# A change to a kernel

A Trainium2 kernel in raw Bass. Each change is traced through the code before it is run; then its result is given, and at the end why.

## The inputs

From the reference program:

~~~python
kernel_name = 'mk_seq_postln_d2_jaxref_r8_59ee39'
~~~

The reference program's inputs, by name, type and shape:

~~~text
L0_attn_x: float32 [16, 256, 256]
L0_attn_W_in: float32 [256, 1312]
L0_attn_A_log: float32 [64]
L0_attn_dt_bias: float32 [64]
L0_attn_B_norm_bias: float32 [1, 64]
L0_attn_C_norm_bias: float32 [1, 64]
L0_attn_W_out: float32 [512, 256]
L0_ffn_wq_gate: int32 [704, 256]
L0_ffn_s_gate: float32 [704]
L0_ffn_wq_up: int32 [704, 256]
L0_ffn_s_up: float32 [704]
L0_ffn_wq_down: int32 [256, 704]
L0_ffn_s_down: float32 [256]
L1_attn_w_qkv: float32 [768, 256]
L1_attn_w_swiglu: float32 [2048, 256]
L1_attn_w_out: float32 [256, 1024]
L1_ffn_W_up: float32 [16, 448, 256]
L1_ffn_W_gate: float32 [16, 448, 256]
L1_ffn_W_down: float32 [16, 256, 448]
L1_ffn_gate_inp: float32 [16, 256]
~~~

## The kernel

This version passes the check below. Parts that the changes do not touch are left out, as marked.

~~~python
from contextlib import ExitStack
import numpy as np
import concourse.bass as bass
from concourse import mybir
F32 = mybir.dt.float32
BF16 = mybir.dt.bfloat16
I32 = mybir.dt.int32
U32 = mybir.dt.uint32
ALU = mybir.AluOpType
ACT = mybir.ActivationFunctionType
AX_X = mybir.AxisListType.X
P = 128
T = 256
NT = T // P
D = 256
DC = D // P
DI = 512
H = 64
HD = DI // H
N = 64
REST = 2 * N + 2 * H + N // 2
LV = 7
# ... lines 23 to 26 left out
NE = 16
TOPK = 4
# ... lines 29 to 39 left out
DVE_A, DVE_B = 20, 16
SUFFIX, PREFIX, STRICT, ONES, SHIFT, EDGE, IDENT = range(LV, LV + 7)
MASK0 = LV + 7
def constant_matrices():
    r, c = np.arange(P)[:, None], np.arange(P)[None, :]
    m = np.zeros((P, MASK0 + LV, P), np.float32)
    for k in range(LV):
# ... lines 47 to 50 left out
        m[:, MASK0 + k] = same & ~right_r & right_c
    m[:, SUFFIX] = r > c
    m[:, PREFIX] = r <= c
    m[:, STRICT] = r < c
    m[:, ONES] = 1
    m[:, SHIFT] = r == c + 1
# ... lines 57 to 59 left out
def tile_count(tokens):
    most = (tokens * TOPK + NE * (P - 1) + NE - 1) // P
    return -(-most // UN) * UN
class Signal:
    def __init__(self, sem, per):
        self.sem, self.per = sem, per
    def at(self, s, k=None):
        return s * self.per + (self.per if k is None else k)
# ... lines 68 to 73 left out
        self.eng, self.sem = eng, sem
# ... lines 75 to 77 left out
    def __init__(self, eng, sem, per):
        self.eng, self.sem, self.per, self.k, self.s = eng, sem, per, 0, 0
    def start(self, s):
        self.s, self.k = s, 0
    def go_on(self, s):
        self.s = s
    def step(self, ins):
        self.k += 1
        ins.then_inc(self.sem, 1)
        self.eng.wait_ge(self.sem, self.s * self.per + self.k)
    def end(self):
        assert self.k == self.per, (self.k, self.per)
def spread(ap, axis, n):
    a = ap.unsqueeze(axis)
    shape = list(a.shape)
# ... lines 93 to 100 stand in the diff
    def one_round(i):
        for name in ORDER:
            s = i + SHIFT_OF[name[0]]
            whole, _, k = name.partition(".")
            if whole in pieces and (not isinstance(i, int) or 0 <= s < nseq):
                pieces[whole](s, *([int(k)] if k else []))
    first, end = 3, max(3, nseq - 1)
    for i in range(-1, first):
        one_round(i)
    if end > first:
        with eng.Fori(first, end) as i:
            one_round(i)
    for i in range(end, nseq + 3):
        one_round(i)
def build(nc, ins, out):
    nseq = ins["x"].shape[0] // T
    ntok = nseq * T
# ... lines 118 to 123 left out
    with ExitStack() as whole:
# ... lines 125 to 127 left out
        layers_block(nc, ins, nseq, cap, ident, small, base, meta_dram, x3_dram)
        experts_block(nc, ins, ntok, cap, ntile, ident, small, base, meta_dram, x3_dram, yk_dram)
        combine_block(nc, nseq, x3_dram, yk_dram, out)
SM_P, SM_E, SM_DST, SM_TRI, SM_I = 0, 1, 1 + NE, 1 + NE + NT * TOPK, 1 + NE + NT * TOPK + NE * NE
def small_constants(ntile):
# ... lines 133 to 138 left out
    s[:, SM_TRI:SM_I] = np.tril(np.ones((NE, NE))).reshape(1, -1)
    s[:, SM_I:] = np.arange(ntile)
    return s
def layers_block(nc, ins, nseq, cap, ident, small, base, meta_dram, x3_dram):
    with ExitStack() as ctx:
        def sb(name, shape, dt=F32):
            return ctx.enter_context(nc.sbuf_tensor(name, shape, dt))
        def sig(name, per):
            return Signal(ctx.enter_context(nc.semaphore(name)), per)
        const = sb("const", [P, MASK0 + LV, P])
# ... lines 149 to 159 left out
        dt_bias = sb("dt_bias", [P, H])
        neg_a = sb("neg_a", [P, H])
        bc_bias = sb("bc_bias", [P, 2, N])
# ... lines 163 to 167 left out
        vl = sb("vl", [P, NT, 2 * H])
        eu = sb("eu", [P, NT, 2 * H])
        rec = sb("rec", [P, NT, 2 * H])
        lnw = sb("lnw", [P, NT, H])
        dt = sb("dt", [P, NT, H])
        d_a = sb("d_a", [P, NT, H])
        ld = sb("ld", [P, NT, H])
        q = sb("q", [P, NT, H])
        g = sb("g", [P, NT, H])
        coef = sb("coef", [P, NT, H])
        dtm = sb("dtm", [P, NT])
        power = sb("power", [P, 4])
        dth = sb("dth", [P, NT, N // 2])
        bcn = sb("bcn", [P, NT, 2, N])
        bct = sb("bct", [P, NT, 2, N])
        bcu = sb("bcu", [P, NT, 2, N])
        bcr = sb("bcr", [P, NT, 2, N])
        ssq = sb("ssq", [P, NT, 2])
        ang = sb("ang", [P, NT, 2, N // 2])
        turns = sb("turns", [P, NT, 2, N // 2])
        cs = sb("cs", [P, NT, 2, N // 2])
        cb = sb("cb", [P, NT])
        bcT = sb("bcT", [N, NT, 2, P])
        decay = sb("decay", [P, LV + 1, NT, H])
        masked = sb("masked", [P, NT, LV, P])
        cb_all = sb("cb_all", [P, NT + 1, P])
# ... lines 194 to 212 left out
        sq_b = sb("sq_b", [P, D])
        scales = sb("scales", [P, 2 * NT])
        qk_ss = sb("qk_ss", [P, NT, 2])
        eq = sb("eq", [P, NT, D])
        wv = sb("wv", [P, NT, 2, D])
        den = sb("den", [P, NT, D])
        yc = sb("yc", [P, NT, D])
        x3 = sb("x3", [P, NT, D])
        x3T = sb("x3T", [P, DC, T])
        logits = sb("logits", [P, NT, NE])
        top = sb("top", [P, NT, 8])
        topi = sb("topi", [P, NT, 8], U32)
        topf = sb("topf", [P, NT, TOPK])
        ez = sb("ez", [P, NT, TOPK])
# ... lines 227 to 233 stand in the diff
        dst = sb("dst", [P, NT, TOPK])
        tok = sb("tok", [P, NT])
        meta = sb("meta", [P, NT, TOPK, 4], U32)
        padding = sb("padding", [P, cap // P, 4], U32)
        pa = ctx.enter_context(nc.psum_tensor("pa", [P, 4, 512], F32))
        pb = ctx.enter_context(nc.psum_tensor("pb", [P, 4, 512], F32))
        ident = ident[:, :]
        def mat(k):
            return const[:, k, :]
        loads = [(const[:, :, :], ins["matrices"]), (ident, ins["matrices"][:, IDENT, :]), (small[:, :], ins["small"]),
                 (w_in[:, :, :], ins["w_in"].rearrange("(c p) n -> p c n", p=P)),
                 (dt_bias[:, :], ins["dt_bias"]), (neg_a[:, :], ins["a_log"]),
                 (bc_bias[:, :, :], ins["bc_bias"]),
                 (w_out[:, :, :], ins["w_out"].rearrange("(c p) n -> p c n", p=P))]
# ... lines 248 to 288 left out
        masked_ready = sig("masked_ready", 2 * NT)
        cb_copied = sig("cb_copied", 1)
        xg_ready = sig("xg_ready", 1)
        u_ready = sig("u_ready", LV + 1)
        level_done = sig("level_done", LV + 1)
        v_scaled = sig("v_scaled", LV + 1)
        y_added = sig("y_added", LV + 2)
# ... lines 296 to 307 left out
        dve_a = sig("dve_a", DVE_A)
        x1_transposed = sig("x1_transposed", 1)
        x1T_ready = sig("x1T_ready", 1)
        ffn_projected = sig("ffn_projected", FJ)
        ffn_silu = sig("ffn_silu", FJ)
        ffn_h = sig("ffn_h", FJ)
        ffn_out = sig("ffn_out", 1)
        x2_ready = sig("x2_ready", NT)
        x2n_ready = sig("x2n_ready", NT)
        x2_transposed = sig("x2_transposed", 1)
        x2T_ready = sig("x2T_ready", 1)
        qk_projected = sig("qk_projected", NT)
        v_projected = sig("v_projected", 1)
        qk_ss_ready = sig("qk_ss_ready", NT * 2)
        qk_rms_ready = sig("qk_rms_ready", 1)
# ... lines 323 to 329 stand in the diff
        sw_projected = sig("sw_projected", SJ)
        sw_silu = sig("sw_silu", SJ)
        sw_h = sig("sw_h", SJ)
        sw_out = sig("sw_out", NT)
        x3_ready = sig("x3_ready", NT)
        x3_transposed = sig("x3_transposed", 1)
        x3T_ready = sig("x3T_ready", 1)
        logits_done = sig("logits_done", 1)
        logits_copied = sig("logits_copied", 1)
        gap_ready = sig("gap_ready", 1)
        top_exp = sig("top_exp", 1)
        chosen_ready = sig("chosen_ready", 1)
        counted = sig("counted", 1)
        meta_ready = sig("meta_ready", 1)
        x3_stored = sig("x3_stored", 16)
# ... lines 345 to 348 left out
        def _(sp):
# ... lines 350 to 372 left out
            run_skewed(sp, nseq, {"N0": load_x, "F1": load_rows, "C7": store_x3})
            sp.wait_ge(x3_stored.sem, x3_stored.at(nseq - 1))
        @block.tensor
        def _(pe):
            mm = nc.tensor.matmul
            pe_carrier = Carrier(pe, pe_waited)
            def project(s, first, width, bank, done):
                for t in range(NT):
                    for c in range(DC):
                        last = mm(pa[:, bank + t, 0:width], xT[:, c, t * P:(t + 1) * P],
                                  w_in[:, c, first:first + width], start=c == 0, stop=c == DC - 1)
                    last.then_inc(done.sem, 1)
            def f1(s):
                if isinstance(s, int) and s == 0:
                    pe.wait_ge(setup_loaded.sem, setup_loaded.at(0))
                pe.wait_ge(xT_in.sem, xT_in.at(s))
                if later(s):
                    pe.wait_ge(ynT_ready.sem, ynT_ready.before(s))
                project(s, 2 * DI, REST, 0, rest_projected)
            def f2(s):
                if later(s):
                    pe.wait_ge(norm1[0].sem, norm1[0].before(s))
                project(s, DI, DI, 2, x_projected)
            def f3(s):
                pe.wait_ge(rest_copied.sem, rest_copied.at(s))
                project(s, 0, DI, 0, z_projected)
# ... lines 399 to 411 stand in the diff
                for k in range(LV):
                    mm(pa[:, k // 4, k % 4 * P:(k % 4 + 1) * P], mat(k), d_a[:, :, :].rearrange("p t h -> p (t h)"),
                       start=True, stop=True)
                mm(pa[:, 1, 3 * P:3 * P + H], mat(SUFFIX), d_a[:, 0, :], start=True, stop=True)
                mm(pa[:, 1, 3 * P + H:4 * P], mat(PREFIX), d_a[:, 1, :], start=True, stop=True
                   ).then_inc(decay_sums.sem, 1)
            def a3(s):
                pe.wait_ge(roped.sem, roped.at(s))
                pe.wait_ge(xs_ready.sem, xs_ready.at(s))
                pe_carrier.take()
                for t in range(NT):
                    for m in range(2):
                        last = nc.tensor.transpose(pa[0:N, 3, (2 * t + m) * P:(2 * t + m + 1) * P],
                                                   bcr[:, t, m, :], ident)
                last.then_inc(bc_transposed.sem, 1)
            def a3_late(s):
                pe.wait_ge(bcT_ready.sem, bcT_ready.at(s))
                pe.wait_ge(g_ready.sem, g_ready.at(s))
                for n, (tb, tc) in enumerate(((0, 0), (1, 1), (0, 1))):
                    last = mm(pa[:, 2, n * P:(n + 1) * P], bcT[:, tb, 0, :], bcT[:, tc, 1, :], start=True, stop=True)
                last.then_inc(cb_ready.sem, 1)
            def a4(s, k):
                if k == 0:
                    pe.wait_ge(decay_ready.sem, decay_ready.at(s))
                    pe.wait_ge(masked_ready.sem, masked_ready.at(s, NT))
                    pe.wait_ge(cb_copied.sem, cb_copied.at(s))
                elif k == 2:
                    pe.wait_ge(masked_ready.sem, masked_ready.at(s))
# ... lines 440 to 442 left out
                if k < LV:
                    for t in range(NT):
                        last = mm(pa[:, 2 * (k % 2) + t, :], masked[:, t, k, :], u[:, k % US, t, :],
                                  start=True, stop=True)
                else:
                    last = mm(pa[:, 2 * (k % 2) + 1, :], cb_all[:, 2, :], u[:, k % US, 0, :], start=True, stop=True)
                last.then_inc(level_done.sem, 1)
            def a5(s):
                for t in range(NT):
                    pe.wait_ge(yn_ready.sem, yn_ready.at(s, t + 1))
                    for c in range(DI // P):
                        last = nc.tensor.transpose(pa[:, t, c * P:(c + 1) * P], y[:, t, c * P:(c + 1) * P], ident)
                    last.then_inc(yn_transposed.sem, 1)
            def a6(s):
                for t in range(NT):
                    pe.wait_ge(ynT_ready.sem, ynT_ready.at(s, t + 1))
                    for c in range(DI // P):
                        last = mm(pa[:, 2, t * D:(t + 1) * D], ynT[:, t, c, :], w_out[:, c, :],
# ... lines 461 to 465 left out
            def transposes(rows, ready, done, s, bank=0):
                pe.wait_ge(ready.sem, ready.at(s))
                for c in range(DC):
                    for t in range(NT):
                        last = nc.tensor.transpose(pb[:, bank, c * T + t * P:c * T + (t + 1) * P],
# ... lines 471 to 474 left out
            def b1(s, j):
# ... lines 476 to 480 left out
                for w, weight in enumerate((w_gate, w_up)):
                    for c in range(DC):
                        last = mm(pb[0:rows, 1 + j % 2, w * T:(w + 1) * T], weight[:, c, j * P:j * P + rows],
                                  x1T[:, c, :], start=c == 0, stop=c == DC - 1)
                last.then_inc(ffn_projected.sem, 1)
            def b2(s):
# ... lines 487 to 489 left out
                for t in range(NT):
                    for j in range(FJ):
# ... lines 492 to 494 left out
                        last = mm(pb[:, 3, t * D:(t + 1) * D], hT[0:rows, j, t * P:(t + 1) * P], w_down[0:rows, j, :],
                                  start=j == 0, stop=j == FJ - 1)
                last.then_inc(ffn_out.sem, 1)
            def b3_first(s):
                transposes(x2n, x2n_ready, x2_transposed, s)
            def b3(s):
                pe.wait_ge(x2T_ready.sem, x2T_ready.at(s))
                for t in range(NT):
                    for c in range(DC):
                        last = mm(pb[:, 1 + t, :], x1T[:, c, t * P:(t + 1) * P], w_qkv[:, c, 0:2 * D],
                                  start=c == 0, stop=c == DC - 1)
                    last.then_inc(qk_projected.sem, 1)
                for t in range(NT):
                    for c in range(DC):
# ... lines 509 to 524 stand in the diff
                if j == 0:
                    pe.wait_ge(ycT_ready.sem, ycT_ready.at(s))
                if j >= 2:
                    pe.wait_ge(sw_h.sem, sw_h.at(s, j - 1))
                for w in range(2):
                    for c in range(DC):
                        o = (1 - w) * SH + j * P
                        last = mm(pb[:, 1 + j % 2, w * T:(w + 1) * T], w_sw[:, c, o:o + P], x1T[:, c, :],
                                  start=c == 0, stop=c == DC - 1)
                last.then_inc(sw_projected.sem, 1)
            def b6(s, t):
                for j in range(SJ):
                    if t == 0 and j in (0, SJ - 1):
                        pe.wait_ge(sw_h.sem, sw_h.at(s, SJ if j else SJ - 1))
                    last = mm(pb[:, 3, t * D:(t + 1) * D], hT[:, j, t * P:(t + 1) * P], w_so[:, j, :],
                              start=j == 0, stop=j == SJ - 1)
                last.then_inc(sw_out.sem, 1)
            def c7(s):
                transposes(x3, x3_ready, x3_transposed, s, 3)
            def c7_late(s):
                pe.wait_ge(x3T_ready.sem, x3T_ready.at(s))
                for t in range(NT):
                    for c in range(DC):
                        last = mm(pb[:, 3, t * NE:(t + 1) * NE], x3T[:, c, t * P:(t + 1) * P], w_route[:, c, :],
                                  start=c == 0, stop=c == DC - 1)
# ... lines 550 to 560 stand in the diff
                                  "B3": b3, "B4": b4, "B5T": b5_first, "B5": b5, "B6": b6, "C7": c7, "C7L": c7_late, "C8": c8})
        @block.scalar
        def _(act):
            act_f = nc.scalar.activation
            act.wait_ge(setup_loaded.sem, setup_loaded.at(0))
            act_f(neg_a[:, :], neg_a[:, :], ACT.Exp).then_inc(a_exp.sem, 1)
            def f1(s):
                for t in range(NT):
                    act.wait_ge(rest_projected.sem, rest_projected.at(s, t + 1))
                    act_f(rest[:, t, :], pa[:, t, 0:REST], ACT.Copy).then_inc(rest_copied.sem, 1)
            def f2(s):
                act.wait_ge(v_ready.sem, v_ready.at(s))
                act_f(eu[:, :, :], vl[:, :, :], ACT.Exp).then_inc(eu_ready.sem, 1)
            def f4(s, k):
                if k == 0:
                    act.wait_ge(w_ready.sem, w_ready.at(s))
                    act_f(lnw[:, :, :], vl[:, :, 0:H], ACT.Ln).then_inc(ln_ready.sem, 1)
                if k != 1:
                    return
                for t in range(NT):
                    act.wait_ge(x_projected.sem, x_projected.at(s, t + 1))
                    act_f(xs[:, t, :], pa[:, 2 + t, :], ACT.Silu).then_inc(xs_ready.sem, 1)
            def f3(s):
                for t in range(NT):
                    act.wait_ge(z_projected.sem, z_projected.at(s, t + 1))
                    act_f(zs[:, t, :], pa[:, t, :], ACT.Silu).then_inc(zs_ready.sem, 1)
            def a2(s):
                act.wait_ge(ang_ready.sem, ang_ready.at(s))
                act_f(cs[:, :, :, :], ang[:, :, :, :], ACT.Sin).then_inc(sin_ready.sem, 1)
            def a2_late(s):
                act.wait_ge(decay_sums.sem, decay_sums.at(s))
                act_f(decay[:, :, :, :].rearrange("p k t h -> p (k t h)"),
                      pa[:, 0:2, :].rearrange("p b n -> p (b n)"), ACT.Exp).then_inc(decay_ready.sem, 1)
            def a3(s):
                act.wait_ge(bc_transposed.sem, bc_transposed.at(s))
                act_f(bcT[:, :, :, :].rearrange("n t m l -> n (t m l)"), pa[0:N, 3, :], ACT.Copy
                      ).then_inc(bcT_ready.sem, 1)
            def a3_late(s):
                act.wait_ge(cb_ready.sem, cb_ready.at(s))
                act_f(cb_all[:, :, :].rearrange("p a b -> p (a b)"), pa[:, 2, 0:3 * P], ACT.Copy
                      ).then_inc(cb_copied.sem, 1)
            def a5(s):
# ... lines 603 to 606 left out
                for t in range(NT):
                    act.wait_ge(yn_transposed.sem, yn_transposed.at(s, t + 1))
                    act_f(ynT[:, t, :, :].rearrange("p c l -> p (c l)"), pa[:, t, :], ACT.Copy
# ... lines 610 to 612 left out
            def transposed(done, ready, s, to=x1T, bank=0):
                act.wait_ge(done.sem, done.at(s))
                act_f(to[:, :, :].rearrange("p c t -> p (c t)"), pb[:, bank, :], ACT.Copy).then_inc(ready.sem, 1)
            def b1_first(s):
                transposed(x1_transposed, x1T_ready, s)
            def b1(s, j):
# ... lines 619 to 622 left out
                act_f(sg[0:rows, j % 2, :], pb[0:rows, 1 + j % 2, 0:T], ACT.Silu,
# ... lines 624 to 626 left out
            def b3(s):
                for t in range(NT):
                    act.wait_ge(qk_projected.sem, qk_projected.at(s, t + 1))
                    for m in range(2):
                        act_f(sq_b[:, :], pb[:, 1 + t, m * D:(m + 1) * D], ACT.Square,
# ... lines 632 to 634 left out
                for t in range(NT):
                    act_f(wv[:, t, 0, :], pb[:, 1 + t, D:2 * D], ACT.Exp, scale=qk_ss[:, t, 1:2]
                          ).then_inc(k_exp.sem, 1)
                for t in range(NT):
                    act_f(eq[:, t, :], pb[:, 1 + t, 0:D], ACT.Exp, scale=qk_ss[:, t, 0:1]).then_inc(q_exp.sem, 1)
            def b5_first(s):
                transposed(yc_transposed, ycT_ready, s)
            def b5(s, j):
# ... lines 643 to 645 left out
                act_f(sg[:, j % 2, :], pb[:, 1 + j % 2, 0:T], ACT.Silu).then_inc(sw_silu.sem, 1)
            def c7(s):
                transposed(x3_transposed, x3T_ready, s, x3T, 3)
            def c7_late(s):
                act.wait_ge(logits_done.sem, logits_done.at(s))
                act_f(logits[:, :, :].rearrange("p t e -> p (t e)"), pb[:, 3, 0:NT * NE], ACT.Copy
# ... lines 652 to 655 left out
            run_skewed(act, nseq, {"F1": f1, "F2": f2, "F3": f3, "F4": f4, "A2": a2, "A2L": a2_late, "A3": a3,
                                   "A3L": a3_late, "A5": a5, "B1T": b1_first, "B1": b1, "B3T": b3_first, "B3": b3, "B5T": b5_first,
                                   "B5": b5, "C7": c7, "C7L": c7_late, "C8": c8})
        @block.gpsimd
        def _(pool):
# ... lines 661 to 679 left out
            def f1(s):
                pa_.start(s)
                pool.wait_ge(bc_squares.sem, bc_squares.at(s))
                root_mean(pa_, ssq[:, :, :].rearrange("p t m -> p (t m)"), N, 1e-6).then_inc(bc_rms.sem, 1)
            def a5(s):
# ... lines 685 to 687 left out
            def a6(s):
                deviation(pa_, norm1, mv1, s)
                pa_.end()
            def b2(s):
# ... lines 692 to 697 left out
                nc.gpsimd.tensor_tensor(scales[:, :], scales[:, :], power[:, :], ALU.pow).then_inc(norm2[1].sem, 1)
            def b3(s):
                pool.wait_ge(qk_ss_ready.sem, qk_ss_ready.at(s))
                pb_.step(root_mean(pb_, qk_ss[:, :, :].rearrange("p t m -> p (t m)"), D, RMS_EPS))
                carrier.take()
                nc.gpsimd.tensor_scalar(qk_ss[:, :, 0:1], qk_ss[:, :, 0:1], -1.0, None, ALU.mult
                                        ).then_inc(qk_rms_ready.sem, 1)
            def a2(s):
                pool.wait_ge(g_ready.sem, g_ready.at(s))
                pool.wait_ge(xs_ready.sem, xs_ready.at(s))
                nc.gpsimd.tensor_tensor(heads(xg[:, :, :]), heads(xs[:, :, :]), spread(g[:, :, :], 3, HD), ALU.mult
                                        ).then_inc(xg_ready.sem, 1)
                pool.wait_ge(coef_ready.sem, coef_ready.at(s))
                nc.gpsimd.tensor_tensor(heads(y[:, :, :]), heads(xs[:, :, :]), spread(coef[:, :, :], 3, HD), ALU.mult
# ... lines 712 to 722 stand in the diff
                pool.wait_ge(y_added.sem, y_added.at(s, k + 1))
                nc.gpsimd.tensor_tensor(y[:, first:NT, :], y[:, first:NT, :], v[:, k % 2, first:NT, :], ALU.add
                                        ).then_inc(y_added.sem, 1)
            def b6(s, t):
                if t < NT - 1:
                    return
                deviation(pb_, norm3, mv2, s)
                pb_.end()
            def d8(s):
                if isinstance(s, int) and s == 0:
                    pool.wait_ge(padding_stored.sem, padding_stored.at(0))
                pool.wait_ge(meta_ready.sem, meta_ready.at(s))
                carrier.take()
                for t in range(NT):
                    for j in range(TOPK):
# ... lines 738 to 745 stand in the diff
            vec = nc.vector
            carrier = Carrier(dve, dve_waited)
            ca = Chain(dve, dve_a.sem, DVE_A)
            cb_ = Chain(dve, dve_b.sem, DVE_B)
            dve.wait_ge(setup_loaded.sem, setup_loaded.at(0))
# ... lines 751 to 756 stand in the diff
            for t in range(NT):
                last = vec.tensor_scalar(tok[:, t:t + 1], small[:, SM_P:SM_P + 1], float(t * P), None, ALU.add)
            last.then_inc(setup_done.sem, 1)
            dve.wait_ge(setup_done.sem, setup_done.at(0))
            def b_and_c():
                return rest[:, :, 0:2 * N].rearrange("p t (m n) -> p t m n", n=N)
            def f1(s):
                ca.start(s)
                dve.wait_ge(rest_copied.sem, rest_copied.at(s))
                o = 2 * N
                ca.step(vec.tensor_tensor(vl[:, :, 0:H], rest[:, :, o:o + H], spread(dt_bias[:, :], 1, NT), ALU.add))
                vec.tensor_scalar(vl[:, :, H:2 * H], rest[:, :, o + H:o + 2 * H], -1.0, None, ALU.mult)
                vec.tensor_scalar(vl[:, :, 0:H], vl[:, :, 0:H], 0.0, -9.3, ALU.min, ALU.max).then_inc(v_ready.sem, 1)
                bc = b_and_c()
                ca.step(vec.tensor_tensor(bct[:, :, :, :], bc, bc, ALU.mult))
                vec.tensor_reduce(ssq[:, :, :], bct[:, :, :, :], AX_X, ALU.add).then_inc(bc_squares.sem, 1)
# ... lines 773 to 775 left out
            def f4(s, k):
                if k == 0:
                    dve.wait_ge(bc_rms.sem, bc_rms.at(s))
                    ca.step(vec.tensor_tensor(bcn[:, :, :, :], b_and_c(), spread(ssq[:, :, :], 3, N), ALU.mult))
                    ca.step(vec.tensor_tensor(bcn[:, :, :, :], bcn[:, :, :, :], spread(bc_bias[:, :, :], 1, NT),
                                              ALU.mult))
                    dve.wait_ge(w_ready.sem, w_ready.at(s))
                    vec.tensor_scalar(rec[:, :, 0:H], vl[:, :, 0:H], -1.0, None, ALU.add)
                    ca.step(vec.tensor_copy(rec[:, :, H:2 * H], vl[:, :, H:2 * H]))
# ... lines 785 to 789 left out
                ca.step(vec.tensor_tensor(dt[:, :, :], eu[:, :, 0:H], rec[:, :, 0:H], ALU.mult))
# ... lines 791 to 793 left out
                vec.tensor_tensor(d_a[:, :, :], dt[:, :, :], spread(neg_a[:, :], 1, NT), ALU.mult)
                vec.tensor_tensor(ld[:, :, :], dt[:, :, :], rec[:, :, H:2 * H], ALU.mult)
                ca.step(vec.tensor_reduce(dtm[:, :], dt[:, :, :], AX_X, ALU.add))
                vec.tensor_tensor(q[:, :, :], dt[:, :, :], ld[:, :, :], ALU.subtract)
                for t in range(NT):
                    last = vec.tensor_scalar(dth[:, t, :], rest[:, t, REST - N // 2:REST], dtm[:, t:t + 1], 1.0 / H,
                                             ALU.mult, ALU.mult)
                last.then_inc(steps_ready.sem, 1)
            def a2(s):
                ca.go_on(s)
                dve.wait_ge(shifted.sem, shifted.at(s))
                cum = pa[:, 2, 2 * H:2 * H + N].rearrange("p (t n) -> p t n", t=NT)
# ... lines 806 to 815 left out
                vec.tensor_tensor(g[:, :, :], ld[:, :, :], pa[:, 2, 0:2 * H].rearrange("p (t h) -> p t h", t=NT),
                                  ALU.add).then_inc(g_ready.sem, 1)
                dve.wait_ge(sin_ready.sem, sin_ready.at(s))
                half = N // 2
                def halves(ap):
                    return ap.rearrange("p t m (f n) -> p t (m f) n", n=half)
                vec.tensor_tensor(halves(bct[:, :, :, :]), halves(bcn[:, :, :, :]), spread(cs[:, :, 0, :], 2, 4), ALU.mult)
                ca.step(vec.tensor_tensor(halves(bcu[:, :, :, :]), halves(bcn[:, :, :, :]), spread(cs[:, :, 1, :], 2, 4),
                                          ALU.mult))
                vec.tensor_tensor(bcr[:, :, :, 0:half], bct[:, :, :, 0:half], bcu[:, :, :, half:N], ALU.add)
                vec.tensor_tensor(bcr[:, :, :, half:N], bct[:, :, :, half:N], bcu[:, :, :, 0:half], ALU.subtract
# ... lines 827 to 829 left out
                ca.step(vec.tensor_reduce(cb[:, :], bct[:, :, 0, :], AX_X, ALU.add))
                vec.tensor_tensor(coef[:, :, :], ld[:, :, :], spread(cb[:, :], 2, H), ALU.mult
# ... lines 832 to 835 left out
            def decayed(s, k):
                tiles = NT if k < LV else 1
                if k >= US:
                    dve.wait_ge(level_done.sem, level_done.at(s, k - US + 1))
                vec.tensor_tensor(heads(u[:, k % US, 0:tiles, :]), heads(xg[:, 0:tiles, :]),
                                  spread(decay[:, k, 0:tiles, :], 3, HD), ALU.mult).then_inc(u_ready.sem, 1)
            def a4(s, k):
                first = 0 if k < LV else 1
# ... lines 844 to 847 left out
                vec.tensor_tensor(heads(v[:, k % 2, first:NT, :]), heads(pa[:, b + first:b + NT, :]),
                                  spread(decay[:, k, first:NT, :], 3, HD), ALU.mult).then_inc(v_scaled.sem, 1)
            def a5(s):
# ... lines 851 to 855 left out
            def a6(s):
# ... lines 857 to 859 left out
                ca.step(vec.tensor_tensor(r1[:, :, :], x_row[:, :, :], pa[:, 2, :].rearrange("p (t d) -> p t d", t=NT),
# ... lines 861 to 865 left out
                if isinstance(s, int) and s == 0:
# ... lines 867 to 876 left out
                    vec.tensor_tensor(w_down[:, 0:FJ - 1, :], w_down[:, 0:FJ - 1, :], spread(s_down[:, :], 1, FJ - 1),
# ... lines 878 to 894 left out
            def b1(s, j):
                rows = min(P, FH - j * P)
                dve.wait_ge(ffn_silu.sem, ffn_silu.at(s, j + 1))
                vec.scalar_tensor_tensor(hT[0:rows, j, :], pb[0:rows, 1 + j % 2, T:2 * T], s_gu[0:rows, 1, j:j + 1],
                                         sg[0:rows, j % 2, :], ALU.mult, ALU.mult).then_inc(ffn_h.sem, 1)
            def b2(s):
                cb_.start(s)
                dve.wait_ge(ffn_out.sem, ffn_out.at(s))
                dve.wait_ge(x1_ready.sem, x1_ready.at(s))
                cb_.step(vec.tensor_tensor(r2[:, :, :], pb[:, 3, :].rearrange("p (t d) -> p t d", t=NT), x1[:, :, :],
                                           ALU.add))
                statistics(cb_, r2, st2, mv2, norm2)
            def b2_late(s):
                dve.wait_ge(norm2[1].sem, norm2[1].at(s))
                for o, to, done in ((NT, x2n, x2n_ready), (0, x2, x2_ready)):
                    for t in range(NT):
                        vec.tensor_scalar(to[:, t, :], r2[:, t, :], mv2[:, t, 0:1], scales[:, o + t:o + t + 1],
                                          ALU.subtract, ALU.mult).then_inc(done.sem, 1)
            def b3(s):
                dve.wait_ge(v_projected.sem, v_projected.at(s))
                for t in range(NT):
# ... lines 916 to 930 stand in the diff
                                  ).then_inc(sw_h.sem, 1)
            def b6(s, t):
                if t < NT - 1:
                    return
                dve.wait_ge(sw_out.sem, sw_out.at(s))
                cb_.step(vec.scalar_tensor_tensor(r2[:, :, :], x2[:, :, :], 2.0,
                                                  pb[:, 3, :].rearrange("p (t d) -> p t d", t=NT), ALU.mult, ALU.add))
                if later(s):
                    dve.wait_ge(x3_stored.sem, x3_stored.before(s))
                layer_norm(cb_, s, r2, st2, mv2, norm3, x3, x3_ready)
            def c7_late(s):
                cb_.go_on(s)
                dve.wait_ge(logits_copied.sem, logits_copied.at(s))
                carrier.take()
                for t in range(NT):
                    last = vec.max(top[:, t, :], logits[:, t, :])
                cb_.step(last)
                carrier.take()
                for t in range(NT):
                    vec.max_index(topi[:, t, :], top[:, t, :], logits[:, t, :])
                vec.tensor_tensor(ez[:, :, :], top[:, :, 0:TOPK], top[:, :, 0:1].broadcast_to([P, NT, TOPK]),
                                  ALU.subtract).then_inc(gap_ready.sem, 1)
                dve.wait_ge(gap_ready.sem, gap_ready.at(s))
                cb_.step(vec.tensor_copy(topf[:, :, :], topi[:, :, 0:TOPK]))
                for t in range(NT):
                    last = vec.tensor_tensor(hot[:, t, :, :], spread(small[:, SM_E:SM_DST], 1, TOPK),
                                             spread(topf[:, t, :], 2, NE), ALU.is_equal)
                cb_.step(last)
                vec.tensor_reduce(chosen[:, :, :], hot[:, :, :, :].rearrange("p t j e -> p t e j"), AX_X, ALU.add
                                  ).then_inc(chosen_ready.sem, 1)
            def c8(s):
                cb_.go_on(s)
                dve.wait_ge(top_exp.sem, top_exp.at(s))
                cb_.step(vec.tensor_reduce(esum[:, :], ez[:, :, :], AX_X, ALU.add))
                cb_.step(vec.reciprocal(esum[:, :], esum[:, :]))
                if later(s):
                    dve.wait_ge(meta_stored.sem, meta_stored.before(s))
                vec.tensor_tensor(meta[:, :, :, 2].bitcast(F32), ez[:, :, :], spread(esum[:, :], 2, TOPK), ALU.mult)
                vec.tensor_copy(meta[:, :, :, 0], dst[:, :, :])
                cb_.step(vec.tensor_copy(meta[:, :, :, 1], spread(tok[:, :], 2, TOPK)))
                vec.tensor_scalar(dst[:, :, :], dst[:, :, :], float(T * TOPK), None, ALU.add)
                vec.tensor_scalar(tok[:, :], tok[:, :], float(T), None, ALU.add)
                dve.wait_ge(counted.sem, counted.at(s))
                cb_.step(vec.tensor_tensor(pos[:, :, :], pb[:, 3, 0:NT * NE].rearrange("p (t e) -> p t e", t=NT),
                                           spread(base[:, :], 1, NT), ALU.add))
                vec.tensor_tensor(base[:, :], base[:, :], pb[:, 3, NT * NE:(NT + 1) * NE], ALU.add)
                for t in range(NT):
                    last = vec.tensor_tensor(hot_pos[:, t, :, :], hot[:, t, :, :], spread(pos[:, t, :], 1, TOPK), ALU.mult)
                cb_.step(last)
                cb_.step(vec.tensor_reduce(slot_f[:, :, :], hot_pos[:, :, :, :], AX_X, ALU.add))
# ... lines 981 to 984 left out
                cb_.end()
            run_skewed(dve, nseq, {"F1": f1, "F2": f2, "F4": f4, "A2": a2, "A2L": a2_late, "AU": decayed, "A4": a4, "A5": a5,
                                   "A6": a6, "B1": b1, "B2": b2, "B2L": b2_late, "B3": b3, "B4": b4, "B5": b5,
                                   "B6": b6, "C7L": c7_late, "C8": c8})
def heads(ap):
    return ap.rearrange("p t (h d) -> p t h d", d=HD)
def experts_block(nc, ins, ntok, cap, ntile, ident, small, base, meta_dram, x3_dram, yk_dram):
# ... lines 992 to 994 left out
    with ExitStack() as ctx:
        def sb(name, shape, dt=F32):
            return ctx.enter_context(nc.sbuf_tensor(name, shape, dt))
        def sig(name, per):
            return Signal(ctx.enter_context(nc.semaphore(name)), per)
# ... lines 1000 to 1021 left out
        py = ctx.enter_context(nc.psum_tensor("py", [P, 512], F32))
# ... lines 1023 to 1043 left out
        def piece_views(e, k):
            if k < 2 * DC:
                return P, EH, lambda part: w_ug[:, e, part, k // 2, k % 2 * EH:(k % 2 + 1) * EH]
            j = (k - 2 * DC) * EJ // 2
            return EC, EJ // 2 * D, lambda part: w_dn[:, e, part, j:j + EJ // 2, :].rearrange("p j d -> p (j d)")
# ... lines 1049 to 1097 left out
            def step(r, m):
                parts(r, m, 4, run=load_meta)
                pieces_of(r, m, load_piece, SS)
            steps(sp, step, -1, ntile)
        @block.tensor
        def _(pe):
            mm = nc.tensor.matmul
# ... lines 1105 to 1112 left out
            def up_gate(r, m):
# ... lines 1114 to 1120 left out
                for w in range(2):
                    n = 0
                    for c in range(DC):
                        for xp, wp in ((0, 0), (0, 1), (1, 0)):
                            last = mm(pu[:, 2 * b + w, 0:EH], xh[:, b, xp, c, :],
# ... lines 1126 to 1138 left out
            def down(r, m):
# ... lines 1140 to 1146 left out
                for j in range(EJ):
                    for hp, wp in ((0, 0), (0, 1), (1, 0)):
                        last = mm(py[:, 0:D], hh[:, b, hp, j, :], w_dn[:, bass.ds(e, 1), wp, j, :],
# ... lines 1150 to 1153 left out
            def step(r, m):
                parts(r, m, 0, run=up_gate)
                parts(r, m, -1, run=transpose_h)
                parts(r, m, 1, run=transpose_x)
                parts(r, m, -2, run=down)
            steps(pe, step, -1, ntile + 2)
        @block.scalar
        def _(act):
            act_f = nc.scalar.activation
            def high(e, k):
                n = e * pieces + k
                rows, width, part = piece_views(e, k)
                act.wait_ge(piece_in[n % SS].sem, piece_in[n % SS].at(n // SS))
                act_f(part(0), stage[0:rows, n % SS, 0:width], ACT.Copy).then_inc(high_done.sem, 1)
# ... lines 1168 to 1187 left out
            def step(r, m):
                pieces_of(r, m, high)
                parts(r, m, -1, run=h_part)
                parts(r, m, 1, run=x_part)
                parts(r, m, 0, run=gate_part)
            steps(act, step, -1, ntile + 2)
        @block.vector
        def _(dve):
# ... lines 1196 to 1201 left out
            chain.step(vec.tensor_tensor(tri[:, :, :], small[:, SM_TRI:SM_I].rearrange("p (a b) -> p a b", a=NE),
                                         spread(tiles_of[:, :], 1, NE), ALU.mult))
            chain.step(vec.tensor_reduce(upto[:, :], tri[:, :, :], AX_X, ALU.add))
            number = small[0:1, SM_I:SM_I + ntile]
            chain.step(vec.tensor_tensor(passed[:, :, :], spread(upto[0:1, :], 1, ntile), spread(number, 2, NE), ALU.is_le))
            chain.step(vec.tensor_reduce(tile_e[:, :], passed[:, :, :], AX_X, ALU.add))
            chain.step(vec.tensor_tensor(passed[:, :, :], passed[:, :, :], spread(tiles_of[0:1, :], 1, ntile), ALU.mult))
            chain.step(vec.tensor_reduce(tile_o[:, :], passed[:, :, :], AX_X, ALU.add))
# ... lines 1210 to 1215 left out
            def low(e, k):
                n = e * pieces + k
                rows, width, part = piece_views(e, k)
                dve.wait_ge(high_done.sem, n + 1)
                vec.tensor_tensor(part(1), stage[0:rows, n % SS, 0:width], part(0), ALU.subtract
# ... lines 1221 to 1247 left out
            def step(r, m):
                pieces_of(r, m, low)
                parts(r, m, -1, run=h_part)
                parts(r, m, 1, run=x_part)
                parts(r, m, 0, run=hidden)
                parts(r, m, -2, run=y_part)
# ... lines 1254 to 1275 left out
            def step(r, m):
                parts(r, m, -3, run=scatter)
                parts(r, m, 3, run=gather)
# ... lines 1279 to 1283 left out
def combine_block(nc, nseq, x3_dram, yk_dram, out):
    CS = 4 if nseq % 4 == 0 else 1
    with ExitStack() as ctx:
        def sb(name, shape, dt=F32):
            return ctx.enter_context(nc.sbuf_tensor(name, shape, dt))
        def sig(name, per):
            return Signal(ctx.enter_context(nc.semaphore(name)), per)
# ... lines 1291 to 1307 left out
        def sequences(eng, run):
            for i in range(min(2 * CS, nseq)):
                run(i, i % CS, i // CS)
            if nseq > 2 * CS:
                with eng.Fori(2, nseq // CS) as r:
# ... lines 1313 to 1325 left out
        def _(pool):
# ... lines 1327 to 1329 left out
            def deviation(i, m, r):
# ... lines 1331 to 1335 left out
                nc.gpsimd.tensor_tensor(mv[:, m, :, 1:2], mv[:, m, :, 1:2], spread(power[:, :], 1, NT), ALU.pow
# ... lines 1337 to 1339 left out
        def _(dve):
# ... lines 1341 to 1343 left out
            def sums(i, m, r):
# ... lines 1345 to 1368 left out
            def step(i, m, r):
                sums(i, m, r)
                if later(i):
                    norm(i - 1, (m - 1) % CS, r + (m - 1) // CS)
            sequences(dve, step)
            norm(nseq - 1, CS - 1, nseq // CS - 1)
        @block.scalar
        def _(act):
# ... lines 1377 to 1381 left out
            for m in range(CS):
                act.wait_ge(stored[m].sem, stored[m].at(nseq // CS - 1))
def host_arrays(i):
# ... lines 1385 to 1389 left out
    return {
        "x": x, "xT": x.T,
        "w_in": a("L0_attn_W_in"), "w_out": a("L0_attn_W_out"),
        "a_log": np.broadcast_to(a("L0_attn_A_log"), (P, H)),
        "dt_bias": np.broadcast_to(a("L0_attn_dt_bias"), (P, H)),
        "bc_bias": np.broadcast_to(np.concatenate([a("L0_attn_B_norm_bias"), a("L0_attn_C_norm_bias")], 0), (P, 2, N)),
# ... lines 1396 to 1415 left out
~~~

## The check

Each version is built for the chip and then run in the instruction-level simulator with its race detector on. The run must end, and the outputs must be finite and agree with the reference within bounds. A version can fail by a data race, a semaphore race, a deadlock, NaN or inf, wrong values, a read of memory that it has not written, or a refusal by the build. The simulator fills memory that was never written with NaN and refuses most reads of bytes that still belong to an earlier tile. The race detector takes semaphore waits and drains, with what follows from them, as order. Queue order serves between TensorE's matmuls and transposes, except in the row-tile case below; on another engine it does not order a compute instruction's write after an earlier compute instruction's read, whatever the distance. It also counts as data races, when nothing orders them, two engines on one PSUM bank and 32-partition quadrant, reads included; two matmuls from different row tiles of one tiling mode into one bank and quadrant; and two Pool instructions in which different Q7 cores both read or both write the same 16 partitions, the cores being counted from each operand's start partition. A wait on an engine's compute instruction covers its earlier compute instructions. Most reads of SBUF or PSUM bytes last written under another tensor's name are refused, padding included.

## Change 1, to the kernel above

~~~diff
--- before.py
+++ after.py
@@ -93,8 +93,8 @@
     shape[axis] = n
     return a.broadcast_to(shape)
 ORDER = (["F1", "D8", "F2", "B1T", "F4.0", "C7", "B1.0", "C7L", "B1.1", "F4.1", "B1.2", "F4.2", "B1.3", "B1.4"]
-         + ["C8", "B1.5", "A2", "B2", "F3", "N0", "A3", "B2L", "B3T", "A2L", "AU.0", "AU.1", "AU.2", "AU.3", "A3L", "B3"]
-         + ["A4.0", "A4.1", "B4", "A4.2", "AU.4", "A4.3", "AU.5", "B5T", "B5.0", "B5.1", "A4.4", "AU.6"]
+         + ["C8", "B1.5", "A2", "B2", "F3", "N0", "A3", "B2L", "B3T", "A2L", "AU.0", "AU.1", "AU.2", "AU.3", "A3L", "B3", "A3M"]
+         + ["A4.0", "A4.1", "B4.0", "B4.1", "A4.2", "AU.4", "A4.3", "AU.5", "B5T", "B5.0", "B5.1", "A4.4", "AU.6"]
          + ["B5.2", "A4.5", "AU.7", "B5.3", "A4.6", "B5.4", "A4.7", "B5.5", "B5.6", "B5.7", "B6.0", "A5", "B6.1", "A6"])
 SHIFT_OF = {"N": 1, "F": 0, "A": 0, "B": -1, "C": -2, "D": -3}
 def run_skewed(eng, nseq, pieces):
@@ -227,7 +227,8 @@
         esum = sb("esum", [P, NT])
         hot = sb("hot", [P, NT, TOPK, NE])
         hot_pos = sb("hot_pos", [P, NT, TOPK, NE])
-        chosen = sb("chosen", [P, NT, NE])
+        chosen = sb("chosen", [P, NT, NE], BF16)
+        count_mats = sb("count_mats", [P, 2, P], BF16)
         pos = sb("pos", [P, NT, NE])
         slot_f = sb("slot_f", [P, NT, TOPK])
         slot = sb("slot", [P, NT, TOPK], U32)
@@ -323,7 +324,8 @@
         k_exp = sig("k_exp", NT)
         q_exp = sig("q_exp", NT)
         wv_ready = sig("wv_ready", NT)
-        cumulated = sig("cumulated", NT)
+        w_cumulated = sig("w_cumulated", 1)
+        v_cumulated = sig("v_cumulated", 1)
         yc_ready = sig("yc_ready", 1)
         yc_transposed = sig("yc_transposed", 1)
         ycT_ready = sig("ycT_ready", 1)
@@ -399,13 +401,11 @@
             def a2(s):
                 pe.wait_ge(steps_ready.sem, steps_ready.at(s))
                 pe.wait_ge(xs_ready.sem, xs_ready.at(s, 1))
-                mm(pa[:, 2, 0:H], mat(SHIFT), q[:, 0, :], start=True, stop=False)
+                mm(pa[:, 2, 0:2 * H], mat(SHIFT), q[:, :, :].rearrange("p t h -> p (t h)"), start=True, stop=False)
                 mm(pa[:, 2, 0:H], mat(EDGE), q[:, 1, :], start=False, stop=True)
-                mm(pa[:, 2, H:2 * H], mat(SHIFT), q[:, 1, :], start=True, stop=True)
                 o = 2 * H
-                mm(pa[:, 2, o:o + N // 2], mat(PREFIX), dth[:, 0, :], start=True, stop=True)
+                mm(pa[:, 2, o:o + N], mat(PREFIX), dth[:, :, :].rearrange("p t n -> p (t n)"), start=True, stop=False)
                 o += N // 2
-                mm(pa[:, 2, o:o + N // 2], mat(PREFIX), dth[:, 1, :], start=True, stop=False)
                 mm(pa[:, 2, o:o + N // 2], mat(ONES), dth[:, 0, :], start=False, stop=True).then_inc(shifted.sem, 1)
             def a2_late(s):
                 pe.wait_ge(zs_ready.sem, zs_ready.at(s))
@@ -509,16 +509,16 @@
                         last = mm(pb[:, 3, t * D:(t + 1) * D], x1T[:, c, t * P:(t + 1) * P], w_qkv[:, c, 2 * D:3 * D],
                                   start=c == 0, stop=c == DC - 1)
                 last.then_inc(v_projected.sem, 1)
-            def b4(s):
-                pe.wait_ge(q_exp.sem, q_exp.at(s))
-                for t in range(NT):
-                    pe.wait_ge(wv_ready.sem, wv_ready.at(s, t + 1))
-                    rhs = wv[:, t, :, :].rearrange("p a d -> p (a d)")
-                    last = mm(pb[:, 1 + t, :], mat(PREFIX), rhs, start=True, stop=t == 0)
-                    if t == 1:
-                        last = mm(pb[:, 1 + t, :], mat(ONES), wv[:, 0, :, :].rearrange("p a d -> p (a d)"),
-                                  start=False, stop=True)
-                    last.then_inc(cumulated.sem, 1)
+            def b4(s, part):
+                if part == 0:
+                    pe.wait_ge(q_exp.sem, q_exp.at(s))
+                else:
+                    pe.wait_ge(wv_ready.sem, wv_ready.at(s))
+                o = part * D
+                mm(pb[:, 1, o:o + D], mat(PREFIX), wv[:, 0, part, :], start=True, stop=True)
+                mm(pb[:, 2, o:o + D], mat(PREFIX), wv[:, 1, part, :], start=True, stop=False)
+                last = mm(pb[:, 2, o:o + D], mat(ONES), wv[:, 0, part, :], start=False, stop=True)
+                last.then_inc((v_cumulated if part else w_cumulated).sem, 1)
             def b5_first(s):
                 transposes(yc, yc_ready, yc_transposed, s)
             def b5(s, j):
@@ -550,11 +550,12 @@
                 last.then_inc(logits_done.sem, 1)
             def c8(s):
                 pe.wait_ge(chosen_ready.sem, chosen_ready.at(s))
-                mm(pb[:, 3, 0:NE], mat(STRICT), chosen[:, 0, :], start=True, stop=True)
-                mm(pb[:, 3, NE:2 * NE], mat(STRICT), chosen[:, 1, :], start=True, stop=False)
-                mm(pb[:, 3, NE:2 * NE], mat(ONES), chosen[:, 0, :], start=False, stop=True)
-                mm(pb[:, 3, 2 * NE:3 * NE], mat(ONES), chosen[:, 0, :], start=True, stop=False)
-                mm(pb[:, 3, 2 * NE:3 * NE], mat(ONES), chosen[:, 1, :], start=False, stop=True
+                strict, ones = count_mats[:, 0, :], count_mats[:, 1, :]
+                mm(pb[:, 3, 0:NE], strict, chosen[:, 0, :], start=True, stop=True)
+                mm(pb[:, 3, NE:2 * NE], strict, chosen[:, 1, :], start=True, stop=False)
+                mm(pb[:, 3, NE:2 * NE], ones, chosen[:, 0, :], start=False, stop=True)
+                mm(pb[:, 3, 2 * NE:3 * NE], ones, chosen[:, 0, :], start=True, stop=False)
+                mm(pb[:, 3, 2 * NE:3 * NE], ones, chosen[:, 1, :], start=False, stop=True
                    ).then_inc(counted.sem, 1)
             run_skewed(pe, nseq, {"F1": f1, "F2": f2, "F3": f3, "A2": a2, "A2L": a2_late, "A3": a3, "A3L": a3_late,
                                   "A4": a4, "A5": a5, "A6": a6, "B1T": b1_first, "B1": b1, "B2": b2, "B3T": b3_first,
@@ -712,11 +713,14 @@
                                         ).then_inc(y_added.sem, 1)
             def a3_late(s):
                 pool.wait_ge(cb_copied.sem, cb_copied.at(s))
-                for k0, k1 in ((0, 2), (2, LV)):
-                    for t in range(NT):
-                        nc.gpsimd.tensor_tensor(masked[:, t, k0:k1, :], spread(cb_all[:, t, :], 1, k1 - k0),
-                                                const[:, MASK0 + k0:MASK0 + k1, :], ALU.mult
-                                                ).then_inc(masked_ready.sem, 1)
+                mask(s, 0, 2)
+            def a3_rest(s):
+                mask(s, 2, LV)
+            def mask(s, k0, k1):
+                for t in range(NT):
+                    nc.gpsimd.tensor_tensor(masked[:, t, k0:k1, :], spread(cb_all[:, t, :], 1, k1 - k0),
+                                            const[:, MASK0 + k0:MASK0 + k1, :], ALU.mult
+                                            ).then_inc(masked_ready.sem, 1)
             def a4(s, k):
                 first = 0 if k < LV else 1
                 pool.wait_ge(v_scaled.sem, v_scaled.at(s, k + 1))
@@ -738,8 +742,8 @@
                         nc.gpsimd.indirect_dma_start(
                             out=meta_dram, out_offset=bass.IndirectOffsetOnAxis(ap=slot[:, t, j:j + 1], axis=0),
                             in_=meta[:, t, j, :], in_offset=None).then_inc(meta_stored.sem, 16)
-            run_skewed(pool, nseq, {"F1": f1, "A2": a2, "A3L": a3_late, "A4": a4, "A5": a5, "A6": a6, "B2": b2, "B3": b3,
-                                    "B6": b6, "D8": d8})
+            run_skewed(pool, nseq, {"F1": f1, "A2": a2, "A3L": a3_late, "A3M": a3_rest, "A4": a4, "A5": a5, "A6": a6, "B2": b2,
+                                    "B3": b3, "B6": b6, "D8": d8})
             pool.wait_ge(meta_stored.sem, meta_stored.at(nseq - 1))
         @block.vector
         def _(dve):
@@ -751,6 +755,7 @@
             dve.wait_ge(a_exp.sem, a_exp.at(0))
             vec.tensor_scalar(neg_a[:, :], neg_a[:, :], -1.0, None, ALU.mult)
             vec.tensor_scalar(bc_bias[:, 1, :], bc_bias[:, 1, :], float(N) ** -0.5, None, ALU.mult)
+            vec.tensor_copy(count_mats[:, :, :], const[:, STRICT:ONES + 1, :])
             vec.memset(base[:, :], 0.0)
             vec.memset(meta[:, :, :, :], 0)
             vec.tensor_copy(dst[:, :, :].rearrange("p t j -> p (t j)"), small[:, SM_DST:SM_TRI])
@@ -916,15 +921,18 @@
                     dve.wait_ge(k_exp.sem, k_exp.at(s, t + 1))
                     vec.tensor_tensor(wv[:, t, 1, :], wv[:, t, 0, :], pb[:, 3, t * D:(t + 1) * D], ALU.mult
                                       ).then_inc(wv_ready.sem, 1)
-            def b4(s):
+            def b4(s, part):
+                if part == 1:
+                    dve.wait_ge(v_cumulated.sem, v_cumulated.at(s))
+                    vec.tensor_tensor(yc[:, :, :], den[:, :, :], pb[:, 1:1 + NT, D:2 * D], ALU.mult
+                                      ).then_inc(yc_ready.sem, 1)
+                    return
                 dve.wait_ge(q_exp.sem, q_exp.at(s))
                 cb_.step(vec.tensor_scalar(eq[:, :, :], eq[:, :, :], 1.0, None, ALU.add))
-                dve.wait_ge(cumulated.sem, cumulated.at(s))
+                dve.wait_ge(w_cumulated.sem, w_cumulated.at(s))
                 cb_.step(vec.scalar_tensor_tensor(den[:, :, :], pb[:, 1:1 + NT, 0:D], 1e-6, eq[:, :, :],
                                                   ALU.add, ALU.mult))
                 cb_.step(vec.reciprocal(den[:, :, :], den[:, :, :]))
-                vec.tensor_tensor(yc[:, :, :], den[:, :, :], pb[:, 1:1 + NT, D:2 * D], ALU.mult
-                                  ).then_inc(yc_ready.sem, 1)
             def b5(s, j):
                 dve.wait_ge(sw_silu.sem, sw_silu.at(s, j + 1))
                 vec.tensor_tensor(hT[:, j, :], pb[:, 1 + j % 2, T:2 * T], sg[:, j % 2, :], ALU.mult
~~~

### Trace

1. The hunks, in the diff's order.
   - ORDER: "A3M" follows "B3"; "B4" becomes "B4.0", "B4.1".
   - SBUF: `chosen` becomes BF16; `count_mats` [P, 2, P] BF16 is new.
   - Semaphores: `cumulated` (per NT) becomes `w_cumulated` and `v_cumulated` (per 1).
   - PE `a2`: four matmuls into pa bank 2 instead of five.
   - PE `b4(s, part)`: writes columns 0:256 of pb banks 1 and 2 in part 0, 256:512 in part 1.
   - PE `c8`: bf16 operands, pb bank 3.
   - Pool: `mask` split between A3L and A3M, `masked_ready`.
   - DVE set-up: copy into `count_mats`.
   - DVE `b4(s, part)`: `den` in part 0, `yc` in part 1.

2. Dispatch. `name.partition(".")` turns "B4.0" into piece "B4" with k=0, and `pieces[whole](s, 0)` matches the two-argument `b4` on PE and DVE. "A3M" has no dot; its first letter gives shift 0, and only Pool's dictionary holds it. Every name reaches a function of the right arity.

3. Pool mask split. Does `masked_ready` still count 2*NT = 4? A3L calls `mask(s, 0, 2)` for two increments and A3M calls `mask(s, 2, 7)` for two more. PE A4.0 waits `masked_ready.at(s, NT)`, that is 2, and A4.2 waits all 4. Between them Pool runs `b3`, waiting `qk_ss_ready`, which comes from ACT's B3 squares over PE's B3 matmuls. PE's B3 stands before A4.0, so Pool's B3 does not depend on A4, and A3M is reached. `cb_all` is already waited for in A3L on the same queue. No cycle appears here.

4. PE `a2`. H=64, N=64. The first matmul writes columns 0:128 with `start=True`; EDGE adds into 0:64 with `start=False`. Bits for 0:64 are set by the first, so it adds. PREFIX then writes 128:192 with `start=True`, which clears the bank's bits but not data; columns 0:128 are finished, so nothing is lost. ONES writes `o` = 160, 160:192, with bits set, and adds `dth[:, 0, :]` to the second tile's prefix. The result equals the old one. Columns 64:128 and 128:160 never see `stop=True`; the Trainium skill's PSUM page states that `last_mm` has no observable effect. Values agree.

5. `count_mats`. `const[:, STRICT:ONES + 1, :]` is indices 9 and 10, so index 0 is STRICT and 1 is ONES. It is written by DVE in set-up; PE waits `chosen_ready`, a later DVE instruction, whose wait covers the earlier copy. Both matmul operands are bf16, entries are 0 or 1, and sums accumulate in fp32, so counts are exact. `chosen` is written by `tensor_reduce(..., ALU.add)` with a BF16 output: sums of 0/1 values over four choices are exact. Whether the builder objects to an add reduction into bf16 is not shown in the printed lines; the Trainium skill does not say. This stays open as a risk.

6. PE `b4` part 0. `pe.wait_ge(q_exp.sem, q_exp.at(s))` waits for both q exponentials on ACT. The k exponentials that write `wv[:, t, 0, :]` precede them on ACT, so they are covered, as are ACT's reads of banks 1 and 2. Bank 1 takes `wv[:, 0, 0, :]`; bank 2 takes tile 1 then adds ONES times tile 0. The last matmul increments `w_cumulated` to s+1. Its inputs and banks are ordered.

7. PE `b4` part 1. Its only wait is `pe.wait_ge(wv_ready.sem, wv_ready.at(s))`. For s=0 that is value 2, reached by DVE's B3 instructions
   `vec.tensor_tensor(wv[:, t, 1, :], ...).then_inc(wv_ready.sem, 1)`.
   DVE's B3 stands before DVE's B4.0 in ORDER. The matmuls then write pb banks 1 and 2, columns 256:512, all 128 partitions. PE has no piece between B4.0 and B4.1.

8. DVE `b4` part 0 at s=0. After `eq` it does `dve.wait_ge(w_cumulated.sem, w_cumulated.at(s))`, value 1, then
   `scalar_tensor_tensor(den, pb[:, 1:1 + NT, 0:D], 1e-6, eq, ...)`
   which reads banks 1 and 2, columns 0:256, all partitions. Does anything keep PE's part 1 away from that read? The read starts only after part 0's last matmul. PE then goes straight into part 1, whose `wv_ready` value was reached before DVE's B4.0. PE neither waits for the `den` step (it increments only `dve_b`, and PE's part 1 does not wait on that) nor does DVE's read wait for `v_cumulated`. The columns differ, but the bank and quadrants are the same. The Trainium skill's PSUM page says a TensorE write and a VectorE read of one bank and quadrant collide even at disjoint columns. In the old code `cumulated.at(s)` was signalled after all the matmuls, so DVE read only after PE had finished both banks. The split removed that.

9. The same pair at a middle trip, s=4: `wv_ready` at 10 comes from B3 of s=4, `w_cumulated` at 5, and the `den` read again has no edge to part 1. On the last sequence it is alike. So every sequence holds the unordered pair, for bank 1 and for bank 2.

10. The remainder of `b4`. DVE still makes three `cb_.step` calls in part 0 and none in part 1, so the DVE_B count of 16 is kept. `yc` reads `den` after the reciprocal's step wait and the V half after `v_cumulated`; that read is ordered. Part 1's `start=True` clears bits only, so part 0's numbers survive.

11. Weighing. Masks, `a2` and the bf16 counts hold up in value. The builder's opinion of the bf16 add reduction is the only unresolved alternative and nothing printed decides it. The PE write of the V half against the DVE read of the W half in pb banks 1 and 2 has no ordering on any schedule, and the two start from the same event. The forecast is a PSUM bank conflict reported as a data race, first at sequence 0.

Verdict before the run: it fails with a data race (chance of passing: 4 in 100).

### Result

The version was refused by the build.

~~~text
ValueError: Not accumulating in float32! This might be a precision bug. Fix or silence `with nc.allow_low_precision(reason=...):`
  line 994, in _: run_skewed(dve, nseq, {"F1": f1, "F2": f2, "F4": f4, "A2": a2, "A2L": a2_late, "AU": decayed, "A4": a4, "A5": a5,
  line 109, in run_skewed: one_round(i)
  line 106, in one_round: pieces[whole](s, *([int(k)] if k else []))
  line 967, in c7_late: vec.tensor_reduce(chosen[:, :, :], hot[:, :, :, :].rearrange("p t j e -> p t e j"), AX_X, ALU.add
~~~

## Why change 1 failed

Another version passed the same check. Against the failing version:

~~~diff
--- before.py
+++ after.py
@@ -514,10 +514,9 @@
                     pe.wait_ge(q_exp.sem, q_exp.at(s))
                 else:
                     pe.wait_ge(wv_ready.sem, wv_ready.at(s))
-                o = part * D
-                mm(pb[:, 1, o:o + D], mat(PREFIX), wv[:, 0, part, :], start=True, stop=True)
-                mm(pb[:, 2, o:o + D], mat(PREFIX), wv[:, 1, part, :], start=True, stop=False)
-                last = mm(pb[:, 2, o:o + D], mat(ONES), wv[:, 0, part, :], start=False, stop=True)
+                mm(pb[:, 1 + part, 0:D], mat(PREFIX), wv[:, 0, part, :], start=True, stop=True)
+                mm(pb[:, 1 + part, D:2 * D], mat(PREFIX), wv[:, 1, part, :], start=True, stop=False)
+                last = mm(pb[:, 1 + part, D:2 * D], mat(ONES), wv[:, 0, part, :], start=False, stop=True)
                 last.then_inc((v_cumulated if part else w_cumulated).sem, 1)
             def b5_first(s):
                 transposes(yc, yc_ready, yc_transposed, s)
@@ -924,13 +923,13 @@
             def b4(s, part):
                 if part == 1:
                     dve.wait_ge(v_cumulated.sem, v_cumulated.at(s))
-                    vec.tensor_tensor(yc[:, :, :], den[:, :, :], pb[:, 1:1 + NT, D:2 * D], ALU.mult
+                    vec.tensor_tensor(yc[:, :, :], den[:, :, :], pb[:, 2, :].rearrange("p (t d) -> p t d", t=NT), ALU.mult
                                       ).then_inc(yc_ready.sem, 1)
                     return
                 dve.wait_ge(q_exp.sem, q_exp.at(s))
                 cb_.step(vec.tensor_scalar(eq[:, :, :], eq[:, :, :], 1.0, None, ALU.add))
                 dve.wait_ge(w_cumulated.sem, w_cumulated.at(s))
-                cb_.step(vec.scalar_tensor_tensor(den[:, :, :], pb[:, 1:1 + NT, 0:D], 1e-6, eq[:, :, :],
+                cb_.step(vec.scalar_tensor_tensor(den[:, :, :], pb[:, 1, :].rearrange("p (t d) -> p t d", t=NT), 1e-6, eq[:, :, :],
                                                   ALU.add, ALU.mult))
                 cb_.step(vec.reciprocal(den[:, :, :], den[:, :, :]))
             def b5(s, j):
@@ -964,8 +963,9 @@
                     last = vec.tensor_tensor(hot[:, t, :, :], spread(small[:, SM_E:SM_DST], 1, TOPK),
                                              spread(topf[:, t, :], 2, NE), ALU.is_equal)
                 cb_.step(last)
-                vec.tensor_reduce(chosen[:, :, :], hot[:, :, :, :].rearrange("p t j e -> p t e j"), AX_X, ALU.add
-                                  ).then_inc(chosen_ready.sem, 1)
+                with nc.allow_low_precision(reason="sums of at most one one are exact"):
+                    vec.tensor_reduce(chosen[:, :, :], hot[:, :, :, :].rearrange("p t j e -> p t e j"), AX_X, ALU.add
+                                      ).then_inc(chosen_ready.sem, 1)
             def c8(s):
                 cb_.go_on(s)
                 dve.wait_ge(top_exp.sem, top_exp.at(s))
~~~

The hunk that redeclares `chosen = sb("chosen", [P, NT, NE], BF16)` changes the output type of an instruction that the diff does not print as changed: in DVE `c7_late`, `vec.tensor_reduce(chosen[:, :, :], ..., AX_X, ALU.add)`. The rule comes from the message: the builder raises "Not accumulating in float32!" for this add reduction unless it stands inside `nc.allow_low_precision(reason=...)`. In the passing kernel the same line wrote an F32 `chosen`, which is what protected it. The refusal comes while `run_skewed` traces the DVE pieces, so no instruction is simulated.

The repair's last hunk wraps the reduction in `with nc.allow_low_precision(reason="sums of at most one one are exact"):`. It silences the check and leaves the arithmetic as it was. That is sound here: `hot` holds results of `ALU.is_equal`, and each sum over `TOPK` = 4 entries is an integer of at most 4, exact in bf16.

The first two hunks do not bear on the message. They move the W half of `b4` into pb bank 1 and the V half into bank 2, so the `den` read and the part 1 matmuls no longer share a bank.

On a chip. The build refuses this version, so no program exists and nothing reaches a chip.

The trace in hindsight. Step 5 found the deciding line and quoted `tensor_reduce(..., ALU.add)` with a BF16 output, then left it as "a risk" because no printed line gave the builder's opinion. The check names a refusal by the build among the ways to fail, and the printed code shows an add reduction whose output had just become BF16 with no `allow_low_precision` around it. Step 11 then ranked a race in simulation above a refusal that would come before any simulation.

Steps 7 to 9 traced a second fault: PE's part 1 writes pb banks 1 and 2 while DVE's `den` read of `pb[:, 1:1 + NT, 0:D]` is unordered with it. No run shows it (not run), since this version never built. The passing version does not have it: `den` reads bank 1 only, and part 1 writes bank 2 only. The counts of steps 7 and 8 (`wv_ready` 2 and `w_cumulated` 1 at s=0) hold. Step 1 miscounts PE `a2`: the old code has six matmuls into pa bank 2, not five, and the new code has four; the outcome does not rest on it.

To carry over. When a buffer's declaration is narrowed to bf16, list every instruction that writes it, unchanged ones included, and check whether any is an add reduction outside `allow_low_precision`; such a refusal precedes any race.
